# A change to a kernel

A Trainium2 kernel in raw Bass. Each change is traced through the code before it is run; then its result is given, and at the end why.

## The inputs

From the reference program:

~~~python
kernel_name = 'mk_xattn_ffn_d1_seqx_r8_71bc03'
~~~

The reference program's inputs, by name, type and shape:

~~~text
x: float32 [16, 128, 128]
ctx_1024: float32 [16, 128, 128]
L0_xattn_Wq: float32 [8, 64]
L0_xattn_bq: float32 [64]
L0_xattn_Wk: float32 [8, 64]
L0_xattn_bk: float32 [64]
L0_xattn_Wv: float32 [8, 64]
L0_xattn_bv: float32 [64]
L0_xattn_Wo: float32 [1024, 128]
L0_xattn_bo: float32 [128]
L0_ffn_router_w: float32 [128, 8]
L0_ffn_wv: float32 [8, 128, 512]
L0_ffn_sv: float32 [8, 1, 512]
L0_ffn_w: float32 [8, 128, 512]
L0_ffn_s: float32 [8, 1, 512]
L0_ffn_w1: float32 [8, 512, 128]
L0_ffn_s1: float32 [8, 1, 128]
~~~

## The kernel

This version passes the check below. Parts that the changes do not touch are left out, as marked.

~~~python
from contextlib import ExitStack
import concourse.bass as bass
from concourse import mybir
ALU = mybir.AluOpType
ACT = mybir.ActivationFunctionType
AX_X = mybir.AxisListType.X
F32 = mybir.dt.float32
I32 = mybir.dt.int32
P = 128
NT = 16
G = 4
NG = NT // G
H = 16
HD = 8
DK = 64
QW = (HD + 1) * H
E = 8
F = 512
FC = F // P
TOP = 2
ROWW = P + 2
TOKENS = NT * P
REGION = TOKENS + P
TILES = (TOP * TOKENS + E * (P - 1)) // P
SPARE = TOP * G
assert SPARE >= TILES - TOP * TOKENS // P
ROWS = E * REGION + SPARE * P
NOWHERE = 1 << 20
XB = 6
EPS = 1e-5
SCALE = DK ** -0.5
def xattn_moe_kernel(nc, x, ctx, Wq, bq, Wk, bk, Wv, bv, Wo, bo, router_w, wv, sv, w, s, w1, s1, out):
    stack = ExitStack()
    with stack:
        def sb(name, shape, dt=F32):
            return stack.enter_context(nc.sbuf_tensor(name, shape, dt))
        def sem(name):
            return stack.enter_context(nc.semaphore(name))
        bank = [stack.enter_context(nc.psum_tensor(f"bank{i}", [P, 512], F32)) for i in range(8)]
        routed = nc.dram_tensor("routed", [ROWS, ROWW], F32, kind="Internal").ap()
        expert_out = nc.dram_tensor("expert_out", [TOP * TOKENS, P], F32, kind="Internal").ap()
        ident = sb("ident", [P, P])
        ones = sb("ones", [P, P])
        before = sb("before", [P, P])
# ... lines 45 to 51 stand in the diff
        tile_no = sb("tile_no", [P, TILES, E])
        pad_rows = sb("pad_rows", [P, ROWW])
        q9 = sb("q9", [HD + 1, DK])
        k9 = sb("k9", [HD + 1, DK])
        v9 = sb("v9", [HD + 1, 2 * DK])
# ... lines 57 to 61 left out
        bv_rep = sb("bv_rep", [P, P])
        wv_diag = sb("wv_diag", [P, HD * (P + H)])
        wo_sb = sb("wo_sb", [P, HD, P])
        bo_b = sb("bo_b", [P, P])
        out_bias = sb("out_bias", [P, P])
        q_proj = sb("q_proj", [P, HD + 1, H])
        q_bias = sb("q_bias", [P, HD + 1, H])
        o_proj = sb("o_proj", [P, P])
        router = sb("router", [P, E])
        x_sb = sb("x_sb", [P, NT, P])
        ctx_sb = sb("ctx_sb", [P, NT, P])
        ctx_ig = sb("ctx_ig", [P, NT, HD, H])
        xb = sb("xb", [P, NT, P])
        x2 = sb("x2", [P, NT, P])
        stats = sb("stats", [P, NT, 6])
        mv = sb("mv", [P, NT, 2])
        rstd = sb("rstd", [P, NT])
        shift = sb("shift", [P, NT])
        vtmp = sb("vtmp", [P, NT])
        xn = sb("xn", [P, 2, P])
        xnT = sb("xnT", [P, 2, P])
        q_sb = sb("q_sb", [P, 2, HD + 1, H])
        qk = sb("qk", [P, 2, HD, H * H])
# ... lines 85 to 98 left out
        rows = sb("rows", [P, G, TOP, ROWW])
        dest = sb("dest", [P, NT, TOP])
        gates = sb("gates", [P, TOP, G])
        rows_i = rows[:, :, :, :].bitcast(I32)
        xn2 = sb("xn2", [P, G, P])
        xn2T = sb("xn2T", [P, G, P])
        r1 = sb("r1", [P, G])
        r2 = sb("r2", [P, G, E])
        r3 = sb("r3", [P, G, E])
        route_p = sb("route_p", [P, G, E])
        eq = sb("eq", [P, G, E])
        best = sb("best", [P, G])
        pick = sb("pick", [P, TOP, G, E])
# ... lines 112 to 117 left out
        pos = sb("pos", [P, G, TOP], I32)
# ... lines 119 to 127 left out
        s_off = sb("s_off", [P, TILES], I32)
# ... lines 129 to 136 stand in the diff
        ctx_flat = ctx_sb[:, :, :].rearrange("p t n -> p (t n)")
        act_sb = ctx_flat[:, 0:2 * F].rearrange("p (b n) -> p b n", b=2)
        hid = ctx_flat[:, 2 * F:4 * F].rearrange("p (b n) -> p b n", b=2)
        x_flat = x_sb[:, :, :].rearrange("p t n -> p (t n)")
        hidT = x_flat[:, 0:2 * F].rearrange("p (b n) -> p b n", b=2)
        yo = x_flat[:, 2 * F:2 * F + XB * P].rearrange("p (b n) -> p b n", b=XB)
# ... lines 143 to 151 stand in the diff
        ln1_eps = sem("ln1_eps")
        ln1_stats = sem("ln1_stats")
        bias_ready, xb_ready, ctx_turned = sem("bias_ready"), sem("xb_ready"), sem("ctx_turned")
        xn_ready, xnT_psum, xnT_ready = sem("xn_ready"), sem("xnT_psum"), sem("xnT_ready")
        q_psum, q_ready, qk_ready = sem("q_psum"), sem("q_ready"), sem("qk_ready")
        s_psum, max_ready, s_shifted = sem("s_psum"), sem("max_ready"), sem("s_shifted")
# ... lines 158 to 164 stand in the diff
        rows_ready, xn2T_psum, xn2T_ready, logits_psum = (
            sem(n) for n in ("rows_ready", "xn2T_psum", "xn2T_ready", "logits_psum"))
        logits_shifted, logits_exp, picked_ready, rank_psum, pos_ready = (
# ... lines 168 to 175 stand in the diff
            sem(n) for n in ("xsT_psum", "xsT_ready", "gate_psum", "val_psum"))
        act_ready, hid_ready, hidT_psum, hidT_ready = (
            sem(n) for n in ("act_ready", "hid_ready", "hidT_psum", "hidT_ready"))
        y_psum, yo_ready = sem("y_psum"), sem("yo_ready")
        got_rows = [sem(f"got_rows{g}") for g in range(NG)]
# ... lines 181 to 186 stand in the diff
                return None
            return t, (AHEAD + j - lag) % 2
        def group_at(g, j, lag):
            if (AHEAD + j - lag) % G:
                return None
            n = g + (AHEAD + j - lag) // G
            return None if isinstance(n, int) and not 0 <= n < NG else (n,)
        def second_on(t):
            return not isinstance(t, int) or t >= 2
        def first_on(t):
            return not isinstance(t, int) or t >= 1
        def attention_steps(eng, step):
            for g in (-1, 0):
                for j in range(G):
                    step(g, j)
            with eng.Fori(1, NG - 1) as g:
                for j in range(G):
                    step(g, j)
            for g in (NG - 1, NG):
                for j in range(G):
                    step(g, j)
        SENT = 16 * G * TOP
# ... lines 209 to 224 left out
            return i + (c // XB + 1)
# ... lines 226 to 250 stand in the diff
                        sp.wait_ge(y_sent[c], 16 * i)
                    r0 = sp.value_load(row_off[0:1, bass.ds(i * XB + c, 1)], min_val=0, max_val=ROWS - P)
                    sp.dma_start(xs[:, c, :], routed[bass.ds(r0, P), :]).then_inc(xs_loaded[c], 16)
# ... lines 254 to 273 left out
            def _(pool):
# ... lines 275 to 302 left out
                                allow_small_or_imprecise_dtypes=True))
# ... lines 304 to 324 stand in the diff
                        pool.wait_ge(eps2_ready, n + 1)
                        pool.tensor_tensor(rstd2[:, :], vtmp2[:, :], minus_half[:, 0:G], ALU.pow).then_inc(rstd2_ready, 1)
# ... lines 327 to 332 stand in the diff
                            pool.wait_ge(z0_ready, t - 1)
                        pool.tensor_tensor(
# ... lines 335 to 361 stand in the diff
                        out=expert_out[:, :],
                        out_offset=bass.IndirectOffsetOnAxis(ap=xs_i[:, t % XB, P:P + 1], axis=0),
                        in_=yo[:, t % XB, :], in_offset=None,
                        bounds_check=last_dest, oob_is_err=False).then_inc(y_sent[t % XB], 16)
            @block.scalar
# ... lines 367 to 392 stand in the diff
                        if second_on(t):
# ... lines 394 to 405 stand in the diff
                        if second_on(t):
                            act.wait_ge(o_psum, t - 1)
                        nc.scalar.copy(zT[:, b, :], bank[4][:, 0:P]).then_inc(zT_ready, 1)
                    if a := tile_at(g, j, 2):
# ... lines 410 to 416 stand in the diff
                        act.wait_ge(xn2T_psum, n + 1)
                        for m in range(G):
# ... lines 419 to 440 stand in the diff
                        act.wait_ge(xsT_psum, t + 1)
                        if second_on(t):
                            act.wait_ge(val_psum, t - 1)
                        nc.scalar.copy(xsT[:, c % 2, :], bank[0][:, 0:P]).then_inc(xsT_ready, 1)
                    if a := ffn_tile(i, k, 1):
                        t, c, _ = a
# ... lines 447 to 451 left out
                    if a := ffn_tile(i, k, 0):
                        t, c, _ = a
# ... lines 454 to 456 left out
                        nc.scalar.copy(hidT[:, c % 2, :], bank[5][:, :]).then_inc(hidT_ready, 1)
                ffn_steps(act, ffn)
            @block.tensor
            def _(pe):
# ... lines 461 to 467 stand in the diff
                pe.wait_ge(setup_dve, 1)
# ... lines 469 to 497 stand in the diff
                            pe.wait_ge(ld_router, 16)
                        pe.wait_ge(pos_ready, n + 1)
                        for m in range(G):
# ... lines 501 to 507 stand in the diff
                        flat = picked[:, :, :].rearrange("p t e -> p (t e)")
                        nc.tensor.matmul(rank, before[:, :], flat, start=True, stop=False)
                        for m in range(1, G):
# ... lines 511 to 535 stand in the diff
                        if isinstance(t, int) and t == 0:
                            pe.wait_ge(xb_ready, 1)
                        if first_on(t):
# ... lines 539 to 545 stand in the diff
                            pe.wait_ge(xn2_ready, n * G + (m + 1))
                            mm = nc.tensor.transpose(bank[6][:, m * P:m * P + P], xn2[:, m, :], ident[:, :])
                        mm.then_inc(xn2T_psum, 1)
                attention_steps(pe, step)
# ... lines 550 to 557 stand in the diff
                        t, c, r = a
# ... lines 559 to 561 left out
                        nc.tensor.transpose(bank[0][:, 0:P], xs[:, c % XB, 0:P], ident[:, :]).then_inc(xsT_psum, 1)
                    if a := ffn_tile(i, k, 1):
                        t, c, _ = a
# ... lines 565 to 592 left out
            def _(dve):
# ... lines 594 to 605 left out
                v.tensor_copy(kT[:, :], bank[0][0:DK, 16:17 + HD]).then_inc(setup_dve, 1)
                small(v.tensor_copy(bv_rep[:, :], bank[0][:, 32 + HD:33 + HD].to_broadcast([P, P])))
                for a in range(2):
                    at = slice(a * DK, a * DK + DK)
                    ins = v.tensor_copy(wv_diag[at, :].rearrange("p (c k) -> p c k", c=HD)[:, :, a * HD:a * HD + HD],
                                        bank[0][at, 32:32 + HD].unsqueeze(1).to_broadcast([DK, HD, HD]))
# ... lines 612 to 638 stand in the diff
                    def routed_step(n, ins):
                        done[0] += 1
                        ins.then_inc(route_step, 1)
                        dve.wait_ge(route_step, n * CHAIN + done[0])
                    def wide(x):
# ... lines 644 to 659 stand in the diff
                        scores = bank[2 + b][:, 0:H * H].rearrange("p (h g) -> p h g", h=H)
                        v.tensor_reduce(neg_max[:, b, :], scores, AX_X, ALU.max, negate=True).then_inc(max_ready, 1)
                        dve.wait_ge(max_ready, t + 1)
                        if second_on(t):
# ... lines 664 to 686 stand in the diff
                        dve.wait_ge(pv_ready, t + 1)
                        v.tensor_reduce(z0[:, b, :], pv[:, b, :, :], AX_X, ALU.add).then_inc(z0_ready, 1)
# ... lines 689 to 694 left out
                    if a := tile_at(g, j, 2):
# ... lines 696 to 698 left out
                        if second_on(t):
                            dve.wait_ge(zT_psum, t - 1)
# ... lines 701 to 707 stand in the diff
                                               ALU.mult, ALU.mult).then_inc(shift2_ready, 1)
                    if a := tile_at(g, j, 3):
                        t, b = a
                        dve.wait_ge(x2_ready, t + 1)
                        m = (AHEAD + j - 3) % G
                        v.bn_stats(stats2[:, m, :], x2[:, t, :]).then_inc(st2_ready, 1)
# ... lines 714 to 726 stand in the diff
                        dve.wait_ge(scattered, (n + 1) * SENT)
                        v.tensor_copy(rows_i[:, :, :, P], dest[:, bass.ds(n * G, G), :]).then_inc(meta_ready, 1)
                        v.tensor_copy(rows[:, :, :, P + 1].rearrange("p t k -> p k t"), gates[:, :, :]).then_inc(meta_ready, 1)
# ... lines 730 to 757 left out
                table(v.tensor_tensor(jumps[:, :, :], passed[:, :, :],
                                      jump[:, :].unsqueeze(1).to_broadcast([P, TILES, E]), ALU.mult))
# ... lines 760 to 765 stand in the diff
                        t, c, _ = a
# ... lines 767 to 802 left out
    for i, (shape, dtype) in enumerate(_OUTS):
# ... lines 804 to 809 left out
~~~

## The check

Each version is built for the chip and then run in the instruction-level simulator with its race detector on. The run must end, and the outputs must be finite and agree with the reference within bounds. A version can fail by a data race, a semaphore race, a deadlock, NaN or inf, wrong values, a read of memory that it has not written, or a refusal by the build. The simulator fills memory that was never written with NaN and refuses most reads of bytes that still belong to an earlier tile.

## Change 1, to the kernel above

~~~diff
--- before.py
+++ after.py
@@ -45,7 +45,7 @@
         head_mask = sb("head_mask", [P, H])
         minus_half = sb("minus_half", [P, NT])
         eps = sb("eps", [P, NT])
-        pause_pool, pause_dve = sb("pause_pool", [P, 1]), sb("pause_dve", [P, 1])
+        pause_dve, pause_act = sb("pause_dve", [P, 1]), sb("pause_act", [P, 1])
         rev = sb("rev", [P, G, E])
         region0 = sb("region0", [P, G, E])
         tile_edges = sb("tile_edges", [P, E, NT])
@@ -129,8 +129,10 @@
         row_off = sb("row_off", [P, TILES], I32)
         pad_off = sb("pad_off", [P, E], I32)
         w_sb = sb("w_sb", [P, 2 * E, F])
-        w_scale = sb("w_scale", [P, 2 * E, F])
+        g_scale = sb("g_scale", [P, E, F])
         w1_sb = sb("w1_sb", [P, E * F])
+        sv_rows = sb("sv_rows", [E * FC, P])
+        sv_col = sb("sv_col", [P, E * FC])
         s1_sb = wo_sb[:, :, :].rearrange("p c n -> p (c n)")
         xs = wv_diag[:, 0:XB * ROWW].rearrange("p (b n) -> p b n", b=XB)
         xsT = wv_diag[:, XB * ROWW:XB * ROWW + 2 * P].rearrange("p (b n) -> p b n", b=2)
@@ -143,9 +145,11 @@
         xs_i = xs[:, :, :].bitcast(I32)
         got = pv[:, :, :, :].rearrange("p a (q m) g -> p (a q) (m g)", q=2)
         fin = qk[:, :, :, :].rearrange("p a (q i) s -> p (a q) (i s)", q=2)
-        ld_small, ld_x, ld_ctx, ld_wo, ld_bo, ld_router = (sem(n) for n in (
-            "ld_small", "ld_x", "ld_ctx", "ld_wo", "ld_bo", "ld_router"))
-        ld_wv, ld_wg, ld_w1, ld_s1 = (sem(n) for n in ("ld_wv", "ld_wg", "ld_w1", "ld_s1"))
+        ld_small, ld_wo, ld_bo, ld_router, ld_sv = (sem(n) for n in (
+            "ld_small", "ld_wo", "ld_bo", "ld_router", "ld_sv"))
+        ld_x = [sem(f"ld_x{g}") for g in range(NG)]
+        ld_ctx = [sem(f"ld_ctx{g}") for g in range(NG)]
+        ld_wv, ld_wg, ld_gs, ld_w1, ld_s1 = (sem(n) for n in ("ld_wv", "ld_wg", "ld_gs", "ld_w1", "ld_s1"))
         pool_set = sem("pool_set")
         setup_pe, setup_dve, setup_step = sem("setup_pe"), sem("setup_dve"), sem("setup_step")
         ln1_mv, ln1_rstd, ln1_shift = sem("ln1_mv"), sem("ln1_rstd"), sem("ln1_shift")
@@ -158,7 +162,8 @@
         p_ready, sum_ready, inv_ready = sem("p_ready"), sem("sum_ready"), sem("inv_ready")
         pv_ready, z0_ready, z_ready = sem("pv_ready"), sem("z0_ready"), sem("z_ready")
         zT_psum, zT_ready, o_psum, x2_ready = (sem(n) for n in ("zT_psum", "zT_ready", "o_psum", "x2_ready"))
-        st2_ready, w_scaled = sem("st2_ready"), sem("w_scaled")
+        sv_ready = sem("sv_ready")
+        st2_ready, w1_scaled, g_scaled = sem("st2_ready"), sem("w1_scaled"), sem("g_scaled")
         mv2_ready, eps2_ready, rstd2_ready, shift2_ready = (
             sem(n) for n in ("mv2_ready", "eps2_ready", "rstd2_ready", "shift2_ready"))
         xn2_ready, carry_ready, meta_ready = sem("xn2_ready"), sem("carry_ready"), sem("meta_ready")
@@ -168,8 +173,8 @@
             sem(n) for n in ("logits_shifted", "logits_exp", "picked_ready", "rank_psum", "pos_ready"))
         route_step = sem("route_step")
         scattered = sem("scattered")
-        counts_psum, table_step, table_ready, padded = (
-            sem(n) for n in ("counts_psum", "table_step", "table_ready", "padded"))
+        counts_psum, table_step, table_ready, padded, padded_too = (
+            sem(n) for n in ("counts_psum", "table_step", "table_ready", "padded", "padded_too"))
         xs_loaded = [sem(f"xs_loaded{b}") for b in range(XB)]
         y_sent = [sem(f"y_sent{b}") for b in range(XB)]
         xsT_psum, xsT_ready, gate_psum, val_psum = (
@@ -181,6 +186,9 @@
         pair_sum, fin_ready, stored = sem("pair_sum"), sem("fin_ready"), sem("stored")
         POOL_SET = 16
         AHEAD = 2
+        NORM, LOGITS, PLACES = 7, 8, 9
+        SENDS = {9: 2, 10: 2, 11: 2, 12: 2}
+        assert sum(SENDS.values()) == G * TOP
         def tile_at(g, j, lag):
             t = g * G + (AHEAD + j - lag)
             if isinstance(t, int) and not 0 <= t < NT:
@@ -226,25 +234,25 @@
         with nc.Block() as block:
             @block.sync
             def _(sp):
-                for k in range(0, NT, G):
-                    sp.dma_start(x_sb[:, k:k + G, :], x.rearrange("t p d -> p t d")[:, k:k + G, :]).then_inc(ld_x, 16)
-                sp.dma_start(wo_sb[:, :, :], Wo.rearrange("(c p) n -> p c n", p=P)).then_inc(ld_wo, 16)
-                sp.dma_start(bo_b[:, :], bo.partition_broadcast(P)).then_inc(ld_bo, 16)
-                sp.dma_start(router[:, :], router_w).then_inc(ld_router, 16)
-                for half, (weight, scale, ld) in enumerate(((wv, sv, ld_wv), (w, s, ld_wg))):
-                    at = slice(half * E, half * E + E)
-                    sp.dma_start(w_sb[:, at, :], weight.rearrange("e d f -> d e f")).then_inc(ld, 16)
-                    sp.dma_start(w_scale[:, at, :].rearrange("p e f -> p (e f)"),
-                                 scale.rearrange("e a f -> (e a f)").partition_broadcast(P)).then_inc(ld, 16)
+                for g in range(NG):
+                    at = slice(g * G, g * G + G)
+                    sp.dma_start(x_sb[:, at, :], x.rearrange("t p d -> p t d")[:, at, :]).then_inc(ld_x[g], 16)
+                    sp.dma_start(ctx_sb[:, at, :], ctx.rearrange("t p d -> p t d")[:, at, :]).then_inc(ld_ctx[g], 16)
+                sp.wait_ge(ld_ctx[NG - 1], 16)
                 sp.dma_start(w1_sb[:, :].rearrange("p (e c n) -> p e c n", e=E, c=FC),
                              w1.rearrange("e (c p) n -> p e c n", p=P)).then_inc(ld_w1, 16)
+                sp.dma_start(w_sb[:, 0:E, :], wv.rearrange("e d f -> d e f")).then_inc(ld_wv, 16)
+                sp.dma_start(w_sb[:, E:2 * E, :], w.rearrange("e d f -> d e f")).then_inc(ld_wg, 16)
+                sp.dma_start(g_scale[:, :, :].rearrange("p e f -> p (e f)"),
+                             s.rearrange("e a f -> (e a f)").partition_broadcast(P)).then_inc(ld_gs, 16)
                 sp.wait_ge(setup_pe, 3)
                 sp.dma_start(s1_sb[:, :], s1.rearrange("e a n -> (e a n)").partition_broadcast(P)).then_inc(ld_s1, 16)
                 sp.wait_ge(table_ready, 1)
-                for e in range(E):
+                for e in range(0, E, 2):
                     r0 = sp.value_load(pad_off[0:1, e:e + 1], min_val=0, max_val=ROWS - P)
                     sp.dma_start(routed[bass.ds(r0, P), :], pad_rows[:, :]).then_inc(padded, 16)
-                sp.wait_ge(padded, 16 * E)
+                sp.wait_ge(padded, 16 * (E // 2))
+                sp.wait_ge(padded_too, 16 * (E // 2))
                 sp.wait_ge(scattered, SENT * (NG + 1))
                 def load(i, c):
                     if not (isinstance(i, int) and i == 0):
@@ -304,21 +312,18 @@
                 built(pool.memset(pad_rows[:, :], 0.0))
                 built(pool.iota(pad_rows[:, P:P + 1].bitcast(I32), pattern=[[0, 1]], base=NOWHERE, channel_multiplier=0))
                 assert steps[0] == POOL_SET
-                assert 16 * SPARE == SENT
-                for n in range(SPARE):
+                assert 16 * SPARE == SENT and SPARE == 2 * G
+                def spare_tile(n):
                     r0 = E * REGION + n * P
                     pool.dma_start(routed[r0:r0 + P, :], pad_rows[:, :]).then_inc(scattered, 16)
-                def carry_wait():
-                    pool.tensor_tensor(pause_pool[:, :], eps[:, 0:1], eps[:, 0:1], ALU.add)
-                pool.wait_ge(ln1_mv, NT)
-                pool.tensor_tensor(vtmp[:, :], mv[:, :, 1], eps[:, :], ALU.add).then_inc(ln1_eps, 1)
-                pool.wait_ge(ln1_eps, 1)
-                pool.tensor_tensor(rstd[:, :], vtmp[:, :], minus_half[:, :], ALU.pow).then_inc(ln1_rstd, 1)
-                pool.wait_ge(bias_ready, 1)
-                pool.tensor_tensor(xb[:, :, :], x_sb[:, :, :],
-                                   out_bias[:, :].unsqueeze(1).to_broadcast([P, NT, P]), ALU.add).then_inc(xb_ready, 1)
+                for g in range(NG):
+                    at = slice(g * G, g * G + G)
+                    pool.wait_ge(ln1_mv, g * G + G)
+                    pool.tensor_tensor(vtmp[:, at], mv[:, at, 1], eps[:, at], ALU.add).then_inc(ln1_eps, 1)
+                    pool.wait_ge(ln1_eps, g + 1)
+                    pool.tensor_tensor(rstd[:, at], vtmp[:, at], minus_half[:, at], ALU.pow).then_inc(ln1_rstd, 1)
                 def step(g, j):
-                    if a := group_at(g, j, 7):
+                    if a := group_at(g, j, NORM):
                         n, = a
                         pool.wait_ge(mv2_ready, n * G + G)
                         pool.tensor_tensor(vtmp2[:, :], mv2[:, :, 1], eps[:, 0:G], ALU.add).then_inc(eps2_ready, 1)
@@ -327,6 +332,10 @@
                     if a := tile_at(g, j, 1):
                         t, b = a
                         if isinstance(t, int) and t == 0:
+                            pool.wait_ge(bias_ready, 1)
+                            pool.tensor_tensor(xb[:, :, :], x_sb[:, :, :],
+                                               out_bias[:, :].unsqueeze(1).to_broadcast([P, NT, P]),
+                                               ALU.add).then_inc(xb_ready, 1)
                             pool.wait_ge(ctx_turned, NG)
                         pool.wait_ge(p_ready, t + 1)
                         if second_on(t):
@@ -335,27 +344,25 @@
                             pv[:, b, :, :].rearrange("p (h i) g -> p h i g", h=H),
                             probs[:, b, :, :].unsqueeze(2).to_broadcast([P, H, HD, H]),
                             ctx_ig[:, t, :, :].unsqueeze(1).to_broadcast([P, H, HD, H]), ALU.mult).then_inc(pv_ready, 1)
-                    if a := tile_at(g, j, 0):
-                        t, _ = a
-                        if isinstance(t, int) and t == 0:
-                            pool.wait_ge(ld_wv, 32)
-                        if (isinstance(t, int) and t == E) or (not isinstance(t, int) and (AHEAD + j) % G == 0):
-                            pool.wait_ge(ld_wg, 32)
-                        pool.tensor_tensor(w_sb[:, t, :], w_sb[:, t, :], w_scale[:, t, :], ALU.mult).then_inc(w_scaled, 1)
-                    if a := group_at(g, j, 9):
-                        n, = a
-                        pool.wait_ge(rows_ready, (n + 2) * TOP)
-                        pool.wait_ge(meta_ready, (n + 1) * 2)
-                        pool.wait_ge(pos_ready, n + 2)
-                        carry_wait()
-                        for m in range(G):
-                            for k in range(TOP):
+                    if isinstance(g, int) and g <= 0:
+                        spare_tile((g + 1) * G + j)
+                    sent = 0
+                    for lag, many in SENDS.items():
+                        if a := group_at(g, j, lag):
+                            n, = a
+                            if sent == 0:
+                                pool.wait_ge(rows_ready, (n + 2) * TOP)
+                                pool.wait_ge(meta_ready, (n + 1) * 2)
+                                pool.wait_ge(pos_ready, n + 2)
+                            for m in range(sent, sent + many):
                                 pool.indirect_dma_start(
                                     out=routed[:, :],
-                                    out_offset=bass.IndirectOffsetOnAxis(ap=pos[:, m, k:k + 1], axis=0),
-                                    in_=rows[:, m, k, :], in_offset=None,
+                                    out_offset=bass.IndirectOffsetOnAxis(ap=pos[:, m // TOP, m % TOP:m % TOP + 1], axis=0),
+                                    in_=rows[:, m // TOP, m % TOP, :], in_offset=None,
                                     bounds_check=last_row).then_inc(scattered, 16)
-                attention_steps(pool, step)
+                        sent += many
+                for t in range(-AHEAD, NT + max(SENDS)):
+                    step((t - AHEAD) // G, (t - AHEAD) % G)
                 for t in range(TILES):
                     pool.wait_ge(yo_ready, t + 1)
                     pool.indirect_dma_start(
@@ -367,26 +374,45 @@
             def _(act):
                 act.sem_inc(xn2T_ready, 1)
                 act.sem_inc(rows_ready, TOP)
+                twice = lambda w: w.unsqueeze(1).to_broadcast([w.shape[0], 2, DK])
                 for to, frm in ((q9[0:HD, :], Wq), (q9[HD:HD + 1, :], bq.unsqueeze(0)),
                                 (k9[0:HD, :], Wk), (k9[HD:HD + 1, :], bk.unsqueeze(0)),
-                                (v9[0:HD, 0:DK], Wv), (v9[0:HD, DK:2 * DK], Wv),
-                                (v9[HD:HD + 1, 0:DK], bv.unsqueeze(0)), (v9[HD:HD + 1, DK:2 * DK], bv.unsqueeze(0))):
+                                (v9[0:HD, :].rearrange("p (a v) -> p a v", a=2), twice(Wv)),
+                                (v9[HD:HD + 1, :].rearrange("p (a v) -> p a v", a=2), twice(bv.unsqueeze(0)))):
                     act.dma_start(to, frm).then_inc(ld_small, 16)
-                for k in range(0, NT, G):
-                    act.dma_start(ctx_sb[:, k:k + G, :], ctx.rearrange("t p d -> p t d")[:, k:k + G, :]).then_inc(ld_ctx, 16)
-                act.wait_ge(ld_ctx, 16 * NG)
-                for k in range(0, NT, G):
-                    nc.scalar.copy(ctx_ig[:, k:k + G, :, :],
-                                   ctx_sb[:, k:k + G, :].rearrange("p t (h i) -> p t i h", h=H)).then_inc(ctx_turned, 1)
+                act.dma_start(wo_sb[:, :, :], Wo.rearrange("(c p) n -> p c n", p=P)).then_inc(ld_wo, 16)
+                act.dma_start(bo_b[:, :], bo.partition_broadcast(P)).then_inc(ld_bo, 16)
+                act.dma_start(sv_rows[:, :], sv.rearrange("e a (c p) -> (e a c) p", p=P)).then_inc(ld_sv, 16)
+                act.dma_start(router[:, :], router_w).then_inc(ld_router, 16)
+                def turn(g):
+                    at = slice(g * G, g * G + G)
+                    act.wait_ge(ld_ctx[g], 16)
+                    nc.scalar.copy(ctx_ig[:, at, :, :],
+                                   ctx_sb[:, at, :].rearrange("p t (h i) -> p t i h", h=H)).then_inc(ctx_turned, 1)
+                turn(0)
                 def step(g, j):
                     if a := tile_at(g, j, -2):
                         t, b = a
-                        if isinstance(t, int) and t == 0:
-                            act.wait_ge(ln1_shift, 1)
+                        if isinstance(t, int) and t % G == 0:
+                            act.wait_ge(ln1_shift, t // G + 1)
                         if second_on(t):
                             act.wait_ge(xnT_psum, t - 1)
                         nc.scalar.activation(xn[:, b, :], x_sb[:, t, :], ACT.Identity, scale=rstd[:, bass.ds(t, 1)],
                                              bias=shift[:, bass.ds(t, 1)]).then_inc(xn_ready, 1)
+                    if a := tile_at(g, j, -1):
+                        t, b = a
+                        act.wait_ge(q_psum, t + 1)
+                        if second_on(t):
+                            act.wait_ge(s_psum, t - 1)
+                        nc.scalar.copy(q_sb[:, b, :, :].rearrange("p i h -> p (i h)"), bank[1][:, 0:QW]).then_inc(q_ready, 1)
+                    if a := tile_at(g, j, -2):
+                        t, b = a
+                        act.wait_ge(xnT_psum, t + 1)
+                        if second_on(t):
+                            act.wait_ge(q_psum, t - 1)
+                        nc.scalar.copy(xnT[:, b, :], bank[0][:, 0:P]).then_inc(xnT_ready, 1)
+                    if isinstance(g, int) and g == -1 and j > 0:
+                        turn(j)
                     if a := tile_at(g, j, 1):
                         t, b = a
                         act.wait_ge(s_shifted, t + 1)
@@ -394,12 +420,18 @@
                             act.wait_ge(pv_ready, t - 1)
                             act.wait_ge(sum_ready, t - 1)
                         nc.scalar.activation(probs[:, b, :, :], shifted[:, b, :, :], ACT.Exp).then_inc(p_ready, 1)
-                    if a := tile_at(g, j, -1):
-                        t, b = a
-                        act.wait_ge(xnT_psum, t + 1)
-                        if second_on(t):
-                            act.wait_ge(q_psum, t - 1)
-                        nc.scalar.copy(xnT[:, b, :], bank[0][:, 0:P]).then_inc(xnT_ready, 1)
+                    if a := group_at(g, j, LOGITS):
+                        n, = a
+                        act.wait_ge(logits_shifted, n + 1)
+                        nc.scalar.activation(r3[:, :, :], r2[:, :, :], ACT.Exp).then_inc(logits_exp, 1)
+                    if a := tile_at(g, j, 4):
+                        t, b = a
+                        if isinstance(t, int) and t == 0:
+                            act.wait_ge(ld_w1, 16)
+                            act.wait_ge(sv_ready, 1)
+                        for c in range(2):
+                            chunk = w1_sb[:, bass.ds((t * 2 + c) * P, P)]
+                            nc.scalar.activation(chunk, chunk, ACT.Copy, scale=sv_col[:, bass.ds(t * 2 + c, 1)]).then_inc(w1_scaled, 1)
                     if a := tile_at(g, j, 2):
                         t, b = a
                         act.wait_ge(zT_psum, t + 1)
@@ -410,7 +442,13 @@
                         t, b = a
                         act.wait_ge(o_psum, t + 1)
                         nc.scalar.copy(x2[:, t, :], bank[5][:, 0:P]).then_inc(x2_ready, 1)
-                    if a := group_at(g, j, 7):
+                    if a := group_at(g, j, PLACES):
+                        n, = a
+                        act.wait_ge(xn2_ready, n * G + G)
+                        act.wait_ge(scattered, (n + 1) * SENT)
+                        for k in range(TOP):
+                            nc.scalar.copy(rows[:, :, k, 0:P], xn2[:, :, :]).then_inc(rows_ready, 1)
+                    if a := group_at(g, j, NORM):
                         n, = a
                         act.wait_ge(shift2_ready, n + 1)
                         act.wait_ge(rows_ready, (n + 1) * TOP)
@@ -419,22 +457,15 @@
                             t = n * G + m
                             nc.scalar.activation(xn2[:, m, :], x2[:, t, :], ACT.Identity, scale=rstd2[:, m:m + 1],
                                                  bias=shift2[:, m:m + 1]).then_inc(xn2_ready, 1)
-                    if a := group_at(g, j, 7):
-                        n, = a
                         act.wait_ge(xn2T_psum, n + 2)
                         act.wait_ge(logits_psum, n + 1)
                         nc.scalar.copy(xn2T[:, :, :].rearrange("p t n -> p (t n)"), bank[6][:, :]).then_inc(xn2T_ready, 1)
-                    if a := group_at(g, j, 8):
-                        n, = a
-                        act.wait_ge(logits_shifted, n + 1)
-                        nc.scalar.activation(r3[:, :, :], r2[:, :, :], ACT.Exp).then_inc(logits_exp, 1)
-                    if a := group_at(g, j, 9):
-                        n, = a
-                        act.wait_ge(xn2_ready, n * G + G)
-                        act.wait_ge(scattered, (n + 1) * SENT)
-                        for k in range(TOP):
-                            nc.scalar.copy(rows[:, :, k, 0:P], xn2[:, :, :]).then_inc(rows_ready, 1)
                 attention_steps(act, step)
+                nc.scalar.activation(pause_act[:, :], eps[:, 0:1], ACT.Gelu_apprx_tanh)
+                act.wait_ge(table_ready, 1)
+                for e in range(1, E, 2):
+                    r0 = act.value_load(pad_off[0:1, e:e + 1], min_val=0, max_val=ROWS - P)
+                    act.dma_start(routed[bass.ds(r0, P), :], pad_rows[:, :]).then_inc(padded_too, 16)
                 def ffn(i, k):
                     if a := ffn_tile(i, k, 2):
                         t, c, _ = a
@@ -461,7 +492,7 @@
                 pe.sem_inc(logits_psum, 1)
                 pe.sem_inc(xn2T_psum, 1)
                 pe.wait_ge(pool_set, 2)
-                pe.wait_ge(ld_small, 16 * 8)
+                pe.wait_ge(ld_small, 16 * 6)
                 nc.tensor.transpose(bank[0][0:DK, 0:HD + 1], q9[:, :], ident[0:HD + 1, 0:HD + 1])
                 nc.tensor.transpose(bank[0][0:DK, 16:17 + HD], k9[:, :], ident[0:HD + 1, 0:HD + 1])
                 nc.tensor.transpose(bank[0][:, 32:33 + HD], v9[:, :], ident[0:HD + 1, 0:HD + 1]).then_inc(setup_pe, 1)
@@ -469,29 +500,37 @@
                 nc.tensor.matmul(bank[1][:, 0:HD + 1], qT_rep[:, :, :].rearrange("p h i -> p (h i)"), kT[:, :],
                                  start=True, stop=True)
                 nc.tensor.matmul(bank[1][:, 16:17 + HD], bq_rep[:, :], kT[:, :], start=True, stop=True).then_inc(setup_pe, 1)
-                pe.wait_ge(setup_dve, 2)
-                pe.wait_ge(ld_wo, 16)
-                for c in range(HD):
-                    nc.tensor.matmul(bank[4][:, 0:P], wv_diag[:, c * P:c * P + P], wo_sb[:, c, :],
-                                     start=(c == 0), stop=(c == HD - 1))
-                for c in range(HD):
-                    mm = nc.tensor.matmul(bank[5][:, 0:P], bv_rep[:, :], wo_sb[:, c, :],
-                                          start=(c == 0), stop=(c == HD - 1))
-                mm.then_inc(setup_pe, 1)
-                pe.wait_ge(setup_dve, 5)
+                pe.wait_ge(setup_dve, 4)
+                def output_projection():
+                    pe.wait_ge(ld_sv, 16)
+                    nc.tensor.transpose(bank[6][:, 0:E * FC], sv_rows[:, :], ident[0:E * FC, 0:E * FC])
+                    pe.wait_ge(ld_wo, 16)
+                    for c in range(HD):
+                        nc.tensor.matmul(bank[4][:, 0:P], wv_diag[:, c * P:c * P + P], wo_sb[:, c, :],
+                                         start=(c == 0), stop=(c == HD - 1))
+                    for c in range(HD):
+                        mm = nc.tensor.matmul(bank[5][:, 0:P], bv_rep[:, :], wo_sb[:, c, :],
+                                              start=(c == 0), stop=(c == HD - 1))
+                    mm.then_inc(setup_pe, 1)
                 def step(g, j):
-                    if a := tile_at(g, j, 0):
-                        t, b = a
-                        pe.wait_ge(qk_ready, t + 1)
-                        if second_on(t):
-                            pe.wait_ge(s_shifted, t - 1)
-                        nc.tensor.matmul(bank[2 + b][:, 0:H * H], ident[:, :],
-                                         q_sb[:, b, HD, :].unsqueeze(2).to_broadcast([P, H, H]), start=True, stop=False)
-                        for i in range(HD):
-                            mm = nc.tensor.matmul(bank[2 + b][:, 0:H * H], ident[:, :], qk[:, b, i, :],
-                                                  start=False, stop=(i == HD - 1))
-                        mm.then_inc(s_psum, 1)
-                    if a := group_at(g, j, 8):
+                    if a := tile_at(g, j, -1):
+                        t, b = a
+                        pe.wait_ge(xnT_ready, t + 1)
+                        if first_on(t):
+                            pe.wait_ge(q_ready, t)
+                        nc.tensor.matmul(bank[1][:, 0:QW], xnT[:, b, :], q_proj[:, :, :].rearrange("p i h -> p (i h)"),
+                                         start=True, stop=False)
+                        nc.tensor.matmul(bank[1][:, 0:QW], ident[:, :], q_bias[:, :, :].rearrange("p i h -> p (i h)"),
+                                         start=False, stop=True).then_inc(q_psum, 1)
+                    if a := tile_at(g, j, -2):
+                        t, b = a
+                        pe.wait_ge(xn_ready, t + 1)
+                        if first_on(t):
+                            pe.wait_ge(xnT_ready, t)
+                        nc.tensor.transpose(bank[0][:, 0:P], xn[:, b, :], ident[:, :]).then_inc(xnT_psum, 1)
+                    if isinstance(g, int) and (g, j) == (-1, 1):
+                        output_projection()
+                    if a := group_at(g, j, LOGITS):
                         n, = a
                         pe.wait_ge(xn2T_ready, n + 2)
                         if isinstance(n, int) and n == 0:
@@ -501,7 +540,18 @@
                             mm = nc.tensor.matmul(bank[7][:, m * E:m * E + E], xn2T[:, m, :], router[:, :],
                                                   start=True, stop=True)
                         mm.then_inc(logits_psum, 1)
-                    if a := group_at(g, j, 9):
+                    if a := tile_at(g, j, 0):
+                        t, b = a
+                        pe.wait_ge(qk_ready, t + 1)
+                        if second_on(t):
+                            pe.wait_ge(s_shifted, t - 1)
+                        nc.tensor.matmul(bank[2 + b][:, 0:H * H], ident[:, :],
+                                         q_sb[:, b, HD, :].unsqueeze(2).to_broadcast([P, H, H]), start=True, stop=False)
+                        for i in range(HD):
+                            mm = nc.tensor.matmul(bank[2 + b][:, 0:H * H], ident[:, :], qk[:, b, i, :],
+                                                  start=False, stop=(i == HD - 1))
+                        mm.then_inc(s_psum, 1)
+                    if a := group_at(g, j, PLACES):
                         n, = a
                         pe.wait_ge(picked_ready, n + 1)
                         rank = bank[7][:, 64:64 + G * E]
@@ -511,25 +561,14 @@
                             nc.tensor.matmul(rank[:, m * E:], ones[:, :], flat[:, 0:(G - m) * E], start=False, stop=False)
                         nc.tensor.matmul(rank, ones[:, :], carry[:, :].unsqueeze(1).to_broadcast([P, G, E]),
                                          start=False, stop=True).then_inc(rank_psum, 1)
-                    if a := tile_at(g, j, -2):
-                        t, b = a
-                        pe.wait_ge(xn_ready, t + 1)
-                        if first_on(t):
-                            pe.wait_ge(xnT_ready, t)
-                        nc.tensor.transpose(bank[0][:, 0:P], xn[:, b, :], ident[:, :]).then_inc(xnT_psum, 1)
                     if a := tile_at(g, j, 2):
                         t, b = a
+                        if isinstance(t, int) and t == 0:
+                            pe.wait_ge(sv_ready, 1)
                         pe.wait_ge(z_ready, t + 1)
                         if first_on(t):
                             pe.wait_ge(zT_ready, t)
                         nc.tensor.transpose(bank[4][:, 0:P], z[:, b, :], ident[:, :]).then_inc(zT_psum, 1)
-                    if a := tile_at(g, j, -1):
-                        t, b = a
-                        pe.wait_ge(xnT_ready, t + 1)
-                        if first_on(t):
-                            pe.wait_ge(q_ready, t)
-                        nc.tensor.matmul(bank[1][:, 0:QW], xnT[:, b, :], q_proj[:, :, :].rearrange("p i h -> p (i h)"),
-                                         start=True, stop=True).then_inc(q_psum, 1)
                     if a := tile_at(g, j, 2):
                         t, b = a
                         pe.wait_ge(zT_ready, t + 1)
@@ -539,7 +578,7 @@
                             pe.wait_ge(x2_ready, t)
                         nc.tensor.matmul(bank[5][:, 0:P], zT[:, b, :], o_proj[:, :], start=True, stop=False)
                         nc.tensor.matmul(bank[5][:, 0:P], ident[:, :], xb[:, t, :], start=False, stop=True).then_inc(o_psum, 1)
-                    if a := group_at(g, j, 7):
+                    if a := group_at(g, j, NORM):
                         n, = a
                         pe.wait_ge(xn2T_ready, n + 1)
                         for m in range(G):
@@ -550,8 +589,9 @@
                 pe.wait_ge(carry_ready, NG)
                 nc.tensor.matmul(bank[6][:, 0:E], ones[:, :], carry[:, :], start=True, stop=True).then_inc(counts_psum, 1)
                 pe.wait_ge(table_ready, 1)
-                pe.wait_ge(w_scaled, 2 * E)
-                pe.wait_ge(ld_w1, 16)
+                pe.wait_ge(w1_scaled, E * FC)
+                pe.wait_ge(ld_wv, 16)
+                pe.wait_ge(g_scaled, 1)
                 w_flat = w_sb[:, :, :].rearrange("p e f -> p (e f)")
                 def ffn(i, k):
                     if a := ffn_tile(i, k, 2):
@@ -612,27 +652,37 @@
                     if a == 0:
                         small(ins)
                 ins.then_inc(setup_dve, 1)
-                dve.wait_ge(ld_x, 16 * NG)
-                for t in range(NT):
-                    v.bn_stats(stats[:, t, :], x_sb[:, t, :]).then_inc(ln1_stats, 1)
-                for t in range(NT):
-                    dve.wait_ge(ln1_stats, t + 1)
-                    v.bn_aggr(mv[:, t, :], stats[:, t, :]).then_inc(ln1_mv, 1)
+                def statistics(g):
+                    dve.wait_ge(ld_x[g], 16)
+                    for t in range(g * G, g * G + G):
+                        v.bn_stats(stats[:, t, :], x_sb[:, t, :]).then_inc(ln1_stats, 1)
+                    for t in range(g * G, g * G + G):
+                        dve.wait_ge(ln1_stats, t + 1)
+                        v.bn_aggr(mv[:, t, :], stats[:, t, :]).then_inc(ln1_mv, 1)
+                def shifts(g):
+                    at = slice(g * G, g * G + G)
+                    dve.wait_ge(ln1_rstd, g + 1)
+                    dve.wait_ge(ln1_mv, g * G + G)
+                    v.scalar_tensor_tensor(shift[:, at], mv[:, at, 0], -1.0, rstd[:, at], ALU.mult, ALU.mult).then_inc(ln1_shift, 1)
+                statistics(0)
                 dve.wait_ge(setup_pe, 2)
                 dve.wait_ge(pool_set, POOL_SET)
                 v.tensor_tensor(q_proj[:, :, :], bank[1][:, 0:HD + 1].unsqueeze(2).to_broadcast([P, HD + 1, H]),
                                 head_mask[:, :].unsqueeze(1).to_broadcast([P, HD + 1, H]), ALU.mult).then_inc(setup_dve, 1)
                 v.tensor_scalar(q_bias[:, :, :], bank[1][:, 16:17 + HD].unsqueeze(2).to_broadcast([P, HD + 1, H]),
                                 SCALE, None, ALU.mult).then_inc(setup_dve, 1)
-                dve.wait_ge(ln1_rstd, 1)
-                dve.wait_ge(ln1_mv, NT)
-                v.scalar_tensor_tensor(shift[:, :], mv[:, :, 0], -1.0, rstd[:, :], ALU.mult, ALU.mult).then_inc(ln1_shift, 1)
-                dve.wait_ge(setup_pe, 3)
-                dve.wait_ge(ld_bo, 16)
-                v.tensor_tensor(out_bias[:, :], bank[5][:, 0:P], bo_b[:, :], ALU.add).then_inc(bias_ready, 1)
-                v.tensor_copy(o_proj[:, :], bank[4][:, 0:P]).then_inc(setup_dve, 1)
-                dve.wait_ge(ctx_turned, NG)
-                dve.wait_ge(setup_dve, 5)
+                shifts(0)
+                statistics(1)
+                statistics(2)
+                statistics(3)
+                for g in range(1, NG):
+                    shifts(g)
+                def output_projection():
+                    dve.wait_ge(setup_pe, 3)
+                    dve.wait_ge(ld_bo, 16)
+                    v.tensor_tensor(out_bias[:, :], bank[5][:, 0:P], bo_b[:, :], ALU.add).then_inc(bias_ready, 1)
+                    v.tensor_copy(o_proj[:, :], bank[4][:, 0:P]).then_inc(setup_dve, 1)
+                    v.tensor_copy(sv_col[:, :], bank[6][:, 0:E * FC]).then_inc(sv_ready, 1)
                 CHAIN = 21
                 def step(g, j):
                     done = [0]
@@ -644,16 +694,17 @@
                         return x.unsqueeze(2).to_broadcast([P, G, E])
                     if a := tile_at(g, j, 0):
                         t, b = a
-                        dve.wait_ge(q_psum, t + 1)
+                        if isinstance(t, int) and t < G:
+                            dve.wait_ge(ctx_turned, min(t * G + 1, NG))
+                        dve.wait_ge(q_ready, t + 1)
                         if second_on(t):
                             dve.wait_ge(s_psum, t - 1)
-                        v.tensor_tensor(q_sb[:, b, :, :], bank[1][:, 0:QW].rearrange("p (i h) -> p i h", h=H),
-                                        q_bias[:, :, :], ALU.add).then_inc(q_ready, 1)
-                        dve.wait_ge(q_ready, t + 1)
                         v.tensor_tensor(qk[:, b, :, :].rearrange("p i (h g) -> p i h g", h=H),
                                         q_sb[:, b, 0:HD, :].unsqueeze(3).to_broadcast([P, HD, H, H]),
                                         ctx_ig[:, t, :, :].unsqueeze(2).to_broadcast([P, HD, H, H]),
                                         ALU.mult).then_inc(qk_ready, 1)
+                        if isinstance(t, int) and t == 0:
+                            output_projection()
                     if a := tile_at(g, j, 1):
                         t, b = a
                         dve.wait_ge(s_psum, t + 1)
@@ -664,23 +715,25 @@
                             dve.wait_ge(p_ready, t - 1)
                         v.tensor_tensor(shifted[:, b, :, :], scores,
                                         neg_max[:, b, :].unsqueeze(2).to_broadcast([P, H, H]), ALU.add).then_inc(s_shifted, 1)
-                    if a := group_at(g, j, 9):
-                        n, = a
-                        done[0] = 1
-                        dve.wait_ge(logits_exp, n + 1)
-                        routed_step(n, v.tensor_reduce(r1[:, :], r3[:, :, :], AX_X, ALU.add))
-                        routed_step(n, v.reciprocal(r1[:, :], r1[:, :]))
-                        routed_step(n, v.tensor_tensor(route_p[:, :, :], r3[:, :, :], wide(r1[:, :]), ALU.mult))
-                        for k in range(TOP):
-                            gate = gates[:, k, :]
-                            routed_step(n, v.tensor_reduce(gate, route_p[:, :, :], AX_X, ALU.max))
-                            routed_step(n, v.tensor_tensor(eq[:, :, :], route_p[:, :, :], wide(gate), ALU.is_equal))
-                            routed_step(n, v.tensor_tensor(eq[:, :, :], eq[:, :, :], rev[:, :, :], ALU.mult))
-                            routed_step(n, v.tensor_reduce(best[:, :], eq[:, :, :], AX_X, ALU.max))
-                            routed_step(n, v.tensor_tensor(pick[:, k, :, :], rev[:, :, :], wide(best[:, :]), ALU.is_equal))
-                            if k == 0:
-                                routed_step(n, v.scalar_tensor_tensor(route_p[:, :, :], pick[:, k, :, :], -2.0,
-                                                                      route_p[:, :, :], ALU.mult, ALU.add))
+                    def best_expert(n, k):
+                        gate = gates[:, k, :]
+                        routed_step(n, v.tensor_reduce(gate, route_p[:, :, :], AX_X, ALU.max))
+                        routed_step(n, v.tensor_tensor(eq[:, :, :], route_p[:, :, :], wide(gate), ALU.is_equal))
+                        routed_step(n, v.tensor_tensor(eq[:, :, :], eq[:, :, :], rev[:, :, :], ALU.mult))
+                        routed_step(n, v.tensor_reduce(best[:, :], eq[:, :, :], AX_X, ALU.max))
+                        routed_step(n, v.tensor_tensor(pick[:, k, :, :], rev[:, :, :], wide(best[:, :]), ALU.is_equal))
+                    if a := group_at(g, j, LOGITS):
+                        n, = a
+                        dve.wait_ge(logits_psum, n + 2)
+                        logits = bank[7][:, 0:G * E].rearrange("p (t e) -> p t e", t=G)
+                        routed_step(n, v.tensor_reduce(r1[:, :], logits, AX_X, ALU.max, negate=True))
+                        v.tensor_tensor(r2[:, :, :], logits, wide(r1[:, :]), ALU.add).then_inc(logits_shifted, 1)
+                    if a := group_at(g, j, PLACES):
+                        n, = a
+                        done[0] = 9
+                        routed_step(n, v.scalar_tensor_tensor(route_p[:, :, :], pick[:, 0, :, :], -2.0,
+                                                              route_p[:, :, :], ALU.mult, ALU.add))
+                        best_expert(n, 1)
                         v.tensor_tensor(picked[:, :, :], pick[:, 0, :, :], pick[:, 1, :, :], ALU.add).then_inc(picked_ready, 1)
                     if a := tile_at(g, j, 2):
                         t, b = a
@@ -701,7 +754,7 @@
                         v.tensor_tensor(z[:, b, :].rearrange("p (h i) -> p h i", h=H),
                                         z0[:, b, :].rearrange("p (h i) -> p h i", h=H),
                                         rowinv[:, b, :].unsqueeze(2).to_broadcast([P, H, HD]), ALU.mult).then_inc(z_ready, 1)
-                    if a := group_at(g, j, 7):
+                    if a := group_at(g, j, NORM):
                         n, = a
                         dve.wait_ge(rstd2_ready, n + 1)
                         v.scalar_tensor_tensor(shift2[:, :], mv2[:, :, 0], -1.0, rstd2[:, :],
@@ -714,13 +767,15 @@
                         dve.wait_ge(st2_ready, t + 1)
                         v.memset(pause_dve[:, :], 0.0)
                         v.bn_aggr(mv2[:, m, :], stats2[:, m, :]).then_inc(mv2_ready, 1)
-                    if a := group_at(g, j, 8):
-                        n, = a
-                        dve.wait_ge(logits_psum, n + 2)
-                        logits = bank[7][:, 0:G * E].rearrange("p (t e) -> p t e", t=G)
-                        routed_step(n, v.tensor_reduce(r1[:, :], logits, AX_X, ALU.max, negate=True))
-                        v.tensor_tensor(r2[:, :, :], logits, wide(r1[:, :]), ALU.add).then_inc(logits_shifted, 1)
-                    if a := group_at(g, j, 9):
+                    if a := group_at(g, j, LOGITS):
+                        n, = a
+                        done[0] = 1
+                        dve.wait_ge(logits_exp, n + 1)
+                        routed_step(n, v.tensor_reduce(r1[:, :], r3[:, :, :], AX_X, ALU.add))
+                        routed_step(n, v.reciprocal(r1[:, :], r1[:, :]))
+                        routed_step(n, v.tensor_tensor(route_p[:, :, :], r3[:, :, :], wide(r1[:, :]), ALU.mult))
+                        best_expert(n, 0)
+                    if a := group_at(g, j, PLACES):
                         n, = a
                         done[0] = 15
                         dve.wait_ge(rank_psum, n + 1)
@@ -760,6 +815,9 @@
                 table(v.tensor_reduce(tile_row[:, :], jumps[:, :, :], AX_X, ALU.add))
                 v.scalar_tensor_tensor(row_off[:, :], tile_no[:, :, 0], float(P), tile_row[:, :],
                                        ALU.mult, ALU.add).then_inc(table_ready, 1)
+                dve.wait_ge(ld_wg, 16)
+                dve.wait_ge(ld_gs, 16)
+                v.tensor_tensor(w_sb[:, E:2 * E, :], w_sb[:, E:2 * E, :], g_scale[:, :, :], ALU.mult).then_inc(g_scaled, 1)
                 dve.wait_ge(ld_s1, 16)
                 def ffn(i, k):
                     if a := ffn_tile(i, k, 1):
~~~

### Trace

1. The diff, hunk by hunk.
- `pause_pool` goes and `pause_act` comes. `w_scale` becomes `g_scale`, half the size, with new `sv_rows` and `sv_col`.
- `ld_x` and `ld_ctx` become one semaphore per group. `ld_sv`, `ld_gs`, `sv_ready`, `w1_scaled`, `g_scaled` and `padded_too` are new.
- Constants NORM=7, LOGITS=8, PLACES=9 and SENDS appear.
- Sync: loads are reordered; it writes the even pads only.
- Pool: LN1 runs per group, `xb` moves to tile 0, spares and scatters are spread over steps, `carry_wait` and the weight scaling go.
- Scalar: `twice` loads, `turn(g)`, the `q_sb` copy, w1 scaling, reordered routing, a Gelu preload, odd pads.
- PE: q bias by matmul, `output_projection` inside step, `sv_rows` transpose in bank 6, reordering.
- Vector: per-group statistics and shifts, `best_expert` split across lags, gate weight scaling.

2. Indices. With T = 4g+j, `tile_at` gives t = T+2-lag: lag -2 gives T+4, -1 gives T+3, 0 gives T+2, 1 gives T+1, 2 gives T, 4 gives T-2. Groups fire at NORM j=1, LOGITS j=2, PLACES j=3 with n=g-1; lags 10, 11, 12 at j=0, 1, 2 with n=g-2. `attention_steps` runs T=-4..19, so lag 4 covers t=0..15 at T=2..17.

3. Pool loop. `range(-AHEAD, NT + max(SENDS))` is -2..27, so T=-4..25. The last scatter (lag 12, n=3) is at T=22 and is covered. `sent` takes 0, 2, 4, 6, hence eight scatters per group. Spares `(g+1)*G+j` give 0..3 and 4..7, before the first send at T=7. Thus `scattered` reaches 128 from the spares, 256 after group 0, and 640 at the end, which equals `SENT * (NG + 1)`. Scalar and Vector at n=1 (T=11) wait for 256; Pool issues the last of group 0 at T=10. `rows`, `pos` and metadata are safe for n=0 through the waits at `sent == 0`, and are rewritten only after full counts.

4. Is `carry_wait` needed? It only wrote `pause_pool`, and the three waits stay ahead of the DMAs on Pool. Each awaited value is attached to the producing instruction, so data order is kept.

5. Startup. Six `ld_small` loads match `16 * 6`. `setup_dve` counts kT 1, wv_diag 2, q_proj 3, q_bias 4; PE waits for 4, which Vector reaches with only `setup_pe` 2 and `pool_set`. LN1: `ln1_mv` 4, 8, 12, 16 feeds `ln1_eps` and `ln1_rstd` 1..4, then `ln1_shift` 1..4. No cycle, since Vector needs only group 0's rstd before it runs groups 1..3.

6. Deadlock in the q path. PE at T, lag -1, waits `xnT_ready` T+4 and `q_ready` T+3, both from Scalar's T-1. Its lag -2 transpose needs `xn_ready` T+5, the first action of Scalar's step T. Scalar's q copy needs `q_psum` T+4 (PE, same step, earlier) and `s_psum` T+2 (PE step T-1). At T=-1 that is `s_psum` 1, produced at PE T=-2 after `qk_ready` 1; Vector needs `q_ready` 1 and `ctx_turned` 1. At T=-1 Vector waits for `ctx_turned` 4; Scalar's `turn(3)` depends on no Vector step of T=-1. It closes.

7. q values and hazards. `ident` times `q_bias` with start False adds the same bias that Vector added. The q_sb slot is rewritten after `s_psum` t-1, meaning tile t-2's matmuls, themselves after its `qk_ready`. Bank 1 is rewritten after `q_ready` t.

8. `output_projection`. PE runs it at T=-3, writing banks 4, 5, 6; Vector drains them at T=-2 after `setup_pe` 3. PE's first lag 2 waits `sv_ready`, issued last by Vector after `o_proj`. No PE wait names `setup_dve` 5 now. The Trainium skill's PSUM page calls the Vector queue strict FIFO, and its VectorE page has the next op held until the pipe drains. The Vector page warns that this is no same-engine read-after-write fence; here, however, the reader is PE, after a later Vector increment and then `z_ready`. Bank 6's next use, NORM at T=5, is later.

9. Shifts inside Fori. Scalar's test `isinstance(t, int) and t % G == 0` covers t=0 and t=4; t=8 and t=12 are symbolic with no `ln1_shift` wait. Does tile 8 at T=4 race? Vector issues `shifts(2)` and `shifts(3)` before its first step, and Scalar had by T=3 waited `s_shifted` 5, a far later Vector increment. The rstd slices are ordered by Vector's own `ln1_rstd` 3 and 4. Queue order plus those waits covers it.

10. Route chain. LOGITS: step 1, then `done[0] = 1` and 2, 3, 4, then `best_expert(n, 0)` 5..9. PLACES resumes at 9: 10, then 11..15, then the printed 15. Issue order is the same as before. `gates[:, 0]` for n+1 is written at T=4n+10, after metadata n at T=4n+7. PE's LOGITS at j=2 needs `xn2T_ready` n+2 from Scalar's j=1; Vector, Scalar exp, Vector then follow one another in the step. Closed.

11. Weights. `sv_rows` is [32,128] with row e*4+c; its transpose gives `sv_col[p, e*4+c]`. w1 chunk t*2+c spans 0..31 in the same (e,c) layout, so rows of w1 are scaled by sv. Since sv multiplies the value branch linearly, this is equal if hid is act(gate) times value; the FFN lines are left out, but `gate_psum`, `val_psum` and the name `g_scale` agree. `w1_scaled` reaches 32 = E*FC. Gate weights wait `ld_wg`, `ld_gs`, then `g_scaled`. A [P,1] scale on an ACTIVATE is supported by the Trainium skill's ScalarE page.

12. Pads. Even e on sync gives 64, odd on scalar gives 64; both are waited before loads. Regions are disjoint, and `pad_rows` is ordered by `table_ready`. `s1` overwrites `wo_sb` after `setup_pe` 3, and Wo's load sits on the unblocked scalar queue. SBUF use shrinks by nearly 16 KiB per partition.

13. Weighing. No cycle, miscount or stale slot follows from the printed lines. The riskiest new access is Scalar reading `shift` and `rstd` for tiles 8..15; it is closed by Vector's issue of all `shifts(g)` ahead of the step whose `s_shifted` Scalar awaits. The expected result is a pass, with an ordering complaint as the residual risk.

Verdict before the run: it passes the check (chance of passing: 80 in 100).

### Result

The version failed with a data race.

~~~text
RaceCondition: Single-core race (core 0)
READ(router) without proper synchronization with prior op WRITE(router) that updates ld_router to 16, but this READ only waited on ld_router >= 0. The prior op is SDMA packets on HWDGE queue of Activation (qActDynamicHW) engines 0,1,2,3,4,5,6,7,8,9,10,11,12,13,14,15 (#9 on engine 0).
Prior Instruction I-674 : ACT DMACopy out=[dt.float32@router_set:[[8, 128], [1, 8]]] in=[dt.float32@in_L0_ffn_router_w_dram_set:[[8, 128], [1, 8]]] queue=qActDynamicHW mode=Copy oob_is_err=True cce_op=AluOpType.bypass single_packet=False ant_dge_precooked=True  update:S[ld_router]+=16
Current Instruction I-1693 :  PE Matmult wait:S[pos_ready]>=R[PE_PE_attention_steps_fori_1578_i_snap_1581] out=[dt.float32@bank7_set:[[512, 128], [1, 8]]] in=[dt.float32@router_set:[[8, 128], [1, 8]], dt.float32@xn2T_set:[[512, 128], [1, 128]]] start_tensor_calc=True stop_tensor_calc=True tile_size=(128, 128) tile_position=(0, 0) 
~~~

## Trying a fix

The message names a PE matmul that reads `router` for bank 7 and counts `ld_router >= 0`; the load raises it to 16. PE has one `ld_router` wait, under `isinstance(n, int) and n == 0`. LOGITS gives j=2 and n=g-1, so n=0 comes at g=1, where `Fori` makes it symbolic: the wait is never built. That was already so before the change, when `router` preceded the `wv` load on one queue and Pool's `ld_wv` wait came before work that PE awaits. Change 1 drops that Pool wait and puts `router` last of Scalar's startup loads, behind every load awaited there. A repair can give PE a real wait before its loop. `output_projection`, called once at (-1, 1), does so. The `sv_ready` and `ld_w1` guards fire at integer tiles.

~~~diff
--- before.py
+++ after.py
@@ -505,4 +505,5 @@
                     pe.wait_ge(ld_sv, 16)
                     nc.tensor.transpose(bank[6][:, 0:E * FC], sv_rows[:, :], ident[0:E * FC, 0:E * FC])
+                    pe.wait_ge(ld_router, 16)
                     pe.wait_ge(ld_wo, 16)
                     for c in range(HD):
@@ -534,6 +535,4 @@
                         n, = a
                         pe.wait_ge(xn2T_ready, n + 2)
-                        if isinstance(n, int) and n == 0:
-                            pe.wait_ge(ld_router, 16)
                         pe.wait_ge(pos_ready, n + 1)
                         for m in range(G):
~~~

PE now waits for the full count of 16 at T=-3, ahead of every LOGITS matmul, and `router` is never rewritten. The load is issued by Scalar before any wait in its startup, so no cycle arises, and no count or space changes. The deleted guard never built a wait. What remains is a second fault behind this one: the later scatters without `carry_wait`, the pads from two queues, or the weight scaling had perhaps not been reached when the race stopped the run. Chance of passing: 80 in 100.

The patched version passed the check.

The run confirms that PE lacked only a built wait on the router load, and no second fault showed; the patched version was not run on a chip. The patch cures the fault. It orders a little more than the fault needs: at (-1, 1) PE waits for `router` ahead of the `Wo` matmuls, which do not read it. The wait could also stand after `mm.then_inc(setup_pe, 1)`. A repair need not put the wait before the loop: an unguarded wait ahead of the LOGITS matmuls, built inside the loop, would order them too (not run). Dropping the guard, a hunk not tested alone, removes code that built nothing.

## Why change 1 failed

The rule is the Trainium skill's DMA page's: a load's own semaphore shows that the data has landed only at its full count. The same page likely explains the old protection: the semaphore write lands after every earlier write of its DMA engine, and both loads span 128 partitions (k = 16). A chip has no ordering either and could read what `router` held before the load, though the early issue makes that improbable (not run).

The trace in hindsight. Step 10 failed. It named only `xn2T_ready` for PE's LOGITS and never tested the `ld_router` guard. Step 1 recorded that loads were reordered, yet no later step asked who awaits `router` on its new queue. Step 9 applied exactly the needed test, finding that `isinstance(t, int)` skips symbolic trips for `ln1_shift`, but did not carry it to the other guards, although step 2 had the indices for it. Step 13 found no cycle, miscount or stale slot and left out a wait that is never emitted. Its expected pass was thus false, and its riskiest access was the wrong one. Step 5 also erred in a detail: before `setup_dve` 3 Vector waits for `ld_x[0]` too, in `statistics(0)`; that load is issued first on the sync queue and waits for nothing, so no cycle follows. The `scattered` totals of step 3, the `setup_dve` count of step 5 and the `s_shifted` 5 of step 9 hold, and the patched version relies on them unchanged.

To carry over. When a change moves a load to another queue, or drops a wait on a load behind it, find a wait for it that is really emitted before its reader. A guard such as `isinstance(n, int) and n == 0` emits nothing if n = 0 falls inside the dynamic loop, and a wait on a later load of the old queue may have been covering it.
